# A change to a kernel

A Trainium2 kernel in Tile for eight cores. Each change is traced through the code before it is run; then its result is given, and at the end why.

## The inputs

From the reference program:

~~~python
kernel_name = 'mk_adj_preln_d1_adj_r2_b501fa'
_drawn_inputs = setup_float32
def setup_float32(seed: int=0):
    np.random.seed(seed)
    _w = jnp.asarray
    def _rec_inputs():
        import jax
        import jax.numpy as jnp
        _gk = jax.random.key(0)
        x = 7.22e-05 + 1 * jax.random.normal(jax.random.fold_in(_gk, 1), (4096, 512), jnp.float32)
        _w = (1.0 + jnp.arange(4096, dtype=jnp.float32)) ** (-0.5)
        _w = _w / _w.mean()
        _pij = jnp.clip(0.000488281 * _w[:, None] * _w[None, :], 0.0, 1.0)
        _a = jax.random.uniform(jax.random.fold_in(_gk, 2), (4096, 4096)) < _pij
        _af = _a.astype(jnp.float32)
        adj = _af
        return (x, adj)
    x, adj = _rec_inputs()
    def _L0_gnn_setup():
        import jax, jax.numpy as jnp
        import numpy as np
        N = 4096
        D = 512
        key = jax.random.key(0)
        ks = jax.random.split(key, 13)
        w_scale = 1.0 / np.sqrt(D)
        inp = {'query': jax.random.normal(ks[0], (N, D), dtype=jnp.float32), 'key': jax.random.normal(ks[1], (N, D), dtype=jnp.float32), 'value': jax.random.normal(ks[2], (N, D), dtype=jnp.float32), 'adj_matrix': jax.random.randint(ks[3], (N, N), 0, 2).astype(jnp.float32), 'Wq': jax.random.normal(ks[4], (D, D), dtype=jnp.float32) * w_scale, 'bq': jax.random.normal(ks[5], (D,), dtype=jnp.float32) * 0.01, 'Wk': jax.random.normal(ks[6], (D, D), dtype=jnp.float32) * w_scale, 'bk': jax.random.normal(ks[7], (D,), dtype=jnp.float32) * 0.01, 'Wv': jax.random.normal(ks[8], (D, D), dtype=jnp.float32) * w_scale, 'bv': jax.random.normal(ks[9], (D,), dtype=jnp.float32) * 0.01, 'Wm': jax.random.normal(ks[10], (D, D), dtype=jnp.float32) * w_scale, 'bm': jax.random.normal(ks[11], (D,), dtype=jnp.float32) * 0.01}
        return inp
    _L0_gnn_all = _L0_gnn_setup()
    _L0_gnn_in = {k: v for k, v in _L0_gnn_all.items() if k in ('key', 'value', 'Wq', 'bq', 'Wk', 'bk', 'Wv', 'bv', 'Wm', 'bm')}
    del _L0_gnn_all
    return {'x': x, 'adj': adj, 'L0_gnn_key': _L0_gnn_in['key'], 'L0_gnn_value': _L0_gnn_in['value'], 'L0_gnn_Wq': _L0_gnn_in['Wq'], 'L0_gnn_bq': _L0_gnn_in['bq'], 'L0_gnn_Wk': _L0_gnn_in['Wk'], 'L0_gnn_bk': _L0_gnn_in['bk'], 'L0_gnn_Wv': _L0_gnn_in['Wv'], 'L0_gnn_bv': _L0_gnn_in['bv'], 'L0_gnn_Wm': _L0_gnn_in['Wm'], 'L0_gnn_bm': _L0_gnn_in['bm']}
def setup_float32(seed=0):
    import zlib
    import numpy as np
    out = dict(_drawn_inputs(seed))
    spreads = {}
    factors = {'L0_gnn_bq': 62.074, 'L0_gnn_bk': 64.0, 'L0_gnn_bv': 7.201, 'L0_gnn_bm': 6.729}
    for name, (base, spread) in spreads.items():
        noise = np.random.default_rng([zlib.crc32(name.encode()), seed]).standard_normal(out[name].shape)
        drawn = base * np.exp(spread * noise) if base else spread * noise
        out[name] = jnp.asarray(drawn.astype(out[name].dtype))
    for name, factor in factors.items():
        out[name] = (out[name] * factor).astype(out[name].dtype)
    return out
def setup_inputs():
    return {k: jnp.asarray(v).astype(jnp.bfloat16) for k, v in setup_float32(0).items()}
~~~

## The kernel

This version passes the check below.

~~~python
from contextlib import ExitStack
import numpy as np
from concourse import mybir, bass
from concourse.masks import make_identity
BF = mybir.dt.bfloat16
F32 = mybir.dt.float32
I32 = mybir.dt.int32
ALU = mybir.AluOpType
ACT = mybir.ActivationFunctionType
AX = mybir.AxisListType
ENG = mybir.EngineType
N = 4096
D = 512
NT = 4
SC = 2e5 / 64.0
BIT30 = 0x40000000
BIGBITS = int(np.float32(2e14).view(np.int32))
GROUPS = [list(range(8))]
def input_shard_spec():
    ax = ("core_a", "core_b", "hbm")
    row = (ax, None)
    return {"x": row, "adj": row, "L0_gnn_key": row, "L0_gnn_value": row, "L0_gnn_Wm": row, "L0_gnn_Wk": (None, ax), "L0_gnn_bm": (ax,)}
def kernel(tc, ins, outs):
    nc = tc.nc
    x, adj, key, value = ins["x"], ins["adj"], ins["L0_gnn_key"], ins["L0_gnn_value"]
    Wq, Wk, Wv, Wm = (ins["L0_gnn_W" + c] for c in "qkvm")
    bq, bk, bv, bm = (ins["L0_gnn_b" + c] for c in "qkvm")
    out = outs[0]
    out_v = out[:, :].rearrange("(r t p) o -> t p r o", r=8, t=NT, p=128)
    with ExitStack() as es:
        pool = lambda name, bufs: es.enter_context(tc.sbuf_pool(name=name, bufs=bufs))
        ppool = lambda name, bufs: es.enter_context(tc.psum_pool(name=name, bufs=bufs))
        cst = pool("cst", 1)
        wp = pool("wp", 1)
        adjp = pool("adjp", 3)
        ttp = pool("ttp", 6)
        mkp = pool("mkp", 2)
        pp = pool("pp", 4)
        ptp = pool("ptp", 4)
        sm = pool("sm", 4)
        yp = pool("yp", 2)
        rcv = pool("rcv", 2)
        ps_s = ppool("ps_s", 2)
        ps_t = ppool("ps_t", 2)
        ps_y = ppool("ps_y", 2)
        def ctile(shape, dt, name):
            return cst.tile(shape, dt, name=name)
        wq = wp.tile([128, 4, D], BF, name="wq", tag="w0")
        wks = ctile([128, 4, 64], BF, "wks")
        wm = ctile([64, D], BF, "wm")
        xt = ctile([128, NT, D], BF, "xt")
        kin = wp.tile([128, 4, D], BF, name="kin", tag="w2")
        bqs = ctile([128, 4], BF, "bqs")
        bks = ctile([128, 4], BF, "bks")
        bvs = ctile([128, 4], BF, "bvs")
        bms = ctile([1, 64], BF, "bms")
        ident = ctile([128, 128], BF, "ident")
        ones = ctile([1, 128], BF, "ones")
        mhalf = ctile([128, NT], F32, "mhalf")
        adjt = {}
        for t in range(NT):
            adjt[t] = None
        def load_adj(t, eng):
            adjt[t] = adjp.tile([128, N], BF, name="adjt", tag="adjt")
            eng.dma_start(out=adjt[t][:], in_=adj[t * 128:(t + 1) * 128, :])
        kp = [ctile([128, 8, D], BF, "kp%d" % u) for u in range(4)]
        vp = [ctile([128, 8, D], BF, "vp%d" % u) for u in range(4)]
        bal = ctile([128, 8, 320], BF, "bal")
        aal = ctile([128, 8, 320], BF, "aal")
        apay = ctile([128, 320], BF, "apay")
        kpay = [ctile([128, D], BF, "kpay%d" % u) for u in range(4)]
        vpay = [ctile([128, D], BF, "vpay%d" % u) for u in range(4)]
        bpay = ctile([128, 320], BF, "bpay")
        w4 = lambda w: w[:, :].rearrange("(p ob) i -> p ob i", ob=4)
        b4 = lambda b: b[:].rearrange("(p ob) -> p ob", ob=4)
        r4 = lambda a: a[:, :].rearrange("(t p) d -> p t d", p=128)
        with tc.manual_schedule(engines={ENG.PE, ENG.SP, ENG.Pool, ENG.Activation, ENG.DVE}):
            wv = wp.tile([128, 4, D], BF, name="wv", tag="w3")
            vin = wp.tile([128, 4, D], BF, name="vin", tag="w1")
            nc.sync.dma_start(out=wq[:], in_=w4(Wq))
            nc.scalar.dma_start(out=wks[:], in_=w4(Wk))
            nc.sync.dma_start(out=xt[:, 0:2, :], in_=r4(x)[:, 0:2, :])
            nc.sync.dma_start(out=xt[:, 2:4, :], in_=r4(x)[:, 2:4, :])
            nc.sync.dma_start(out=kin[:], in_=r4(key))
            warm = vpay[3]
            nc.vector.memset(warm[:], 0.0)
            make_identity(nc, ident[:])
            nc.gpsimd.dma_start(out=bqs[:], in_=b4(bq))
            nc.gpsimd.dma_start(out=bks[:], in_=b4(bk))
            nc.gpsimd.dma_start(out=bvs[:], in_=b4(bv))
            nc.gpsimd.dma_start(out=bms[:], in_=bm[:].rearrange("(a o) -> a o", a=1))
            nc.vector.memset(ones[:], 1.0)
            nc.vector.memset(mhalf[:], -0.5)
            nc.vector.memset(bpay[:, 256:320], 0.0)
            nc.vector.memset(apay[:, 256:320], 0.0)
            psw_ = ps_s.tile([128, D], F32, name="pswarm", tag="pss")
            for i in range(7):
                nc.tensor.matmul(psw_[:], lhsT=warm[:, 0:128], rhs=warm[:], start=True, stop=True)
            st = ctile([128, NT, 6], F32, "st")
            mv = ctile([128, NT, 2], F32, "mv")
            ve = ctile([128, NT], F32, "ve")
            rstd = ctile([128, NT], F32, "rstd")
            nmr = ctile([128, NT], F32, "nmr")
            h = vpay
            hT = ctile([128, 4, NT * 128], BF, "hT")
            def ln_stats(t0):
                for t in (t0, t0 + 1):
                    nc.vector.bn_stats(out=st[:, t, :], in_=xt[:, t, :])
                for t in (t0, t0 + 1):
                    nc.vector.bn_aggr(out=mv[:, t, :], in_=st[:, t, :])
                sl = slice(t0, t0 + 2)
                nc.vector.tensor_scalar(out=ve[:, sl], in0=mv[:, sl, 1], scalar1=1e-5, scalar2=None, op0=ALU.add)
                nc.gpsimd.tensor_tensor(out=rstd[:, sl], in0=ve[:, sl], in1=mhalf[:, sl], op=ALU.pow)
            def ln_h(t0):
                sl = slice(t0, t0 + 2)
                nc.vector.scalar_tensor_tensor(out=nmr[:, sl], in0=mv[:, sl, 0], scalar=-1.0, in1=rstd[:, sl], op0=ALU.mult, op1=ALU.mult)
                for t in (t0, t0 + 1):
                    nc.vector.tensor_scalar(out=h[t][:], in0=xt[:, t, :], scalar1=rstd[:, t:t + 1], scalar2=nmr[:, t:t + 1], op0=ALU.mult, op1=ALU.add)
            qT = ctile([128, 4, NT * 128], BF, "qT")
            qb = ctile([128, 4], F32, "qb")
            qbs = ctile([128, 4], F32, "qbs")
            cc_ = ctile([128, 4], BF, "cc_")
            s_sb = ctile([128, NT], F32, "s_sb")
            c_sb = ctile([128, 1], F32, "c_sb")
            wmT = ctile([128, 4, 64], BF, "wmT")
            vcopy = nc.vector.tensor_copy
            acopy = nc.scalar.copy
            def a_slice():
                ps = ps_t.tile([128, 4, 64], F32, name="psA", tag="pst")
                for ib in range(4):
                    for ob in range(4):
                        nc.tensor.matmul(ps[:, ib, :], lhsT=wq[:, ob, ib * 128:(ib + 1) * 128], rhs=wks[:, ob, :], start=ob == 0, stop=ob == 3)
                pr = ps_y.tile([1, 64], F32, name="pqr", tag="psy")
                for ob in range(4):
                    nc.tensor.matmul(pr[:], lhsT=bqs[:, ob:ob + 1], rhs=wks[:, ob, :], start=ob == 0, stop=ob == 3)
                acopy(out=apay[:, 0:256].rearrange("p (a b) -> p a b", a=4), in_=ps[:])
                acopy(out=apay[0:1, 256:320], in_=pr[:])
            def key_T(u, evac):
                ps = ps_s.tile([128, 4, 128], BF, name="psk", tag="pss")
                for jb in range(4):
                    nc.tensor.transpose(ps[:, jb, :], kin[:, u, jb * 128:(jb + 1) * 128], ident[:])
                evac(out=kpay[u][:].rearrange("p (a b) -> p a b", a=4), in_=ps[:])
            def h_T(t):
                ps = ps_s.tile([128, 4, 128], BF, name="psh", tag="pss")
                for ib in range(4):
                    nc.tensor.transpose(ps[:, ib, :], h[t][:, ib * 128:(ib + 1) * 128], ident[:])
                nc.vector.tensor_scalar(out=hT[:, :, t * 128:(t + 1) * 128], in0=ps[:], scalar1=0.0, scalar2=None, op0=ALU.max)
            def small_cols():
                pc = ps_y.tile([128, 5], F32, name="pc", tag="psy")
                for ib in range(4):
                    for ob in range(4):
                        nc.tensor.matmul(pc[:, ib:ib + 1], lhsT=wq[:, ob, ib * 128:(ib + 1) * 128], rhs=bks[:, ob:ob + 1], start=ob == 0, stop=ob == 3)
                for ob in range(4):
                    nc.tensor.matmul(pc[:, 4:5], lhsT=bqs[:, ob:ob + 1].to_broadcast([128, 128]), rhs=bks[:, ob:ob + 1], start=ob == 0, stop=ob == 3)
                nc.vector.tensor_copy(out=cc_[:], in_=pc[:, 0:4])
                nc.vector.tensor_copy(out=c_sb[:], in_=pc[:, 4:5])
            def q_bias():
                pq = ps_y.tile([128, 4], F32, name="pq", tag="psy")
                for r in range(8):
                    hp = r % 2 * 64
                    nc.tensor.matmul(pq[hp:hp + 64, r // 2:r // 2 + 1], lhsT=aal[0:1, r, 256:320], rhs=ones[:, 0:1], start=True, stop=True)
                nc.vector.tensor_copy(out=qb[:], in_=pq[:])
                nc.vector.tensor_scalar(out=qbs[:], in0=pq[:], scalar1=SC, scalar2=None, op0=ALU.mult)
            def q_T(jb):
                ps = ps_t.tile([128, D], F32, name="psq", tag="pst")
                for ib in range(4):
                    nc.tensor.matmul(ps[:], lhsT=A[:, ib, jb * 128:(jb + 1) * 128], rhs=hT[:, ib, :], start=ib == 0, stop=ib == 3)
                if jb % 2:
                    nc.vector.tensor_scalar(out=qT[:, jb, :], in0=ps[:], scalar1=qb[:, jb:jb + 1], scalar2=SC, op0=ALU.add, op1=ALU.mult)
                else:
                    nc.scalar.activation(out=qT[:, jb, :], in_=ps[:], func=ACT.Identity, bias=qbs[:, jb:jb + 1], scale=SC)
            def s_cols():
                psn = ps_y.tile([128, NT], F32, name="psn", tag="psy")
                for t in range(NT):
                    for ib in range(4):
                        nc.tensor.matmul(psn[:, t:t + 1], lhsT=hT[:, ib, t * 128:(t + 1) * 128], rhs=cc_[:, ib:ib + 1], start=ib == 0, stop=ib == 3)
                nc.vector.tensor_scalar(out=s_sb[:], in0=psn[:], scalar1=c_sb[:], scalar2=SC, op0=ALU.add, op1=ALU.mult)
            def b_slice_T():
                ps = ps_t.tile([128, 4, 64], BF, name="psw", tag="pst")
                for eb in range(4):
                    nc.tensor.transpose(ps[:, eb, :], wm[:].rearrange("p (e f) -> p f e", f=4)[:, eb, :], ident[0:64, 0:64])
                acopy(out=wmT[:], in_=ps[:])
            def b_slice():
                psb = ps_t.tile([128, 4, 64], F32, name="psB", tag="pst")
                for db in range(4):
                    for eb in range(4):
                        nc.tensor.matmul(psb[:, db, :], lhsT=wv[:, eb, db * 128:(db + 1) * 128], rhs=wmT[:, eb, :], start=eb == 0, stop=eb == 3)
                pcr = ps_y.tile([1, 64], F32, name="pcr", tag="psy")
                for eb in range(4):
                    nc.tensor.matmul(pcr[:], lhsT=bvs[:, eb:eb + 1], rhs=wmT[:, eb, :], start=eb == 0, stop=eb == 3)
                acopy(out=bpay[:, 0:256].rearrange("p (a b) -> p a b", a=4), in_=psb[:])
                nc.vector.tensor_tensor(out=bpay[0:1, 256:320], in0=pcr[:], in1=bms[:], op=ALU.add)
            def val_T(mb):
                ps = ps_t.tile([128, 4, 128], BF, name="psv", tag="pst")
                for db in range(4):
                    nc.tensor.transpose(ps[:, db, :], vin[:, mb, db * 128:(db + 1) * 128], ident[:])
                acopy(out=valT[:, :, mb * 128:(mb + 1) * 128], in_=ps[:])
            def v_block(mb):
                ps = ps_t.tile([128, 8, 64], F32, name="psV", tag="pst")
                for db in range(4):
                    nc.tensor.matmul(ps[:], lhsT=valT[:, db, mb * 128:(mb + 1) * 128], rhs=bal[:, :, db * 64:(db + 1) * 64], start=db == 0, stop=False)
                nc.tensor.matmul(ps[:], lhsT=ones[:], rhs=bal[0:1, :, 256:320], start=False, stop=True)
                acopy(out=vpay[mb][:].rearrange("p (a b) -> p a b", a=8), in_=ps[:])
            tts, mxs, nms, prs, rss, ypss, pts = {}, {}, {}, {}, {}, {}, {}
            def S(t, u):
                ps = ps_s.tile([128, 1024], F32, name="pss", tag="pss")
                for hf in range(2):
                    for jb in range(4):
                        nc.tensor.matmul(ps[:, hf * 512:(hf + 1) * 512], lhsT=qT[:, jb, t * 128:(t + 1) * 128], rhs=kp[u][:, hf * 4:hf * 4 + 4, jb * 128:(jb + 1) * 128], start=jb == 0, stop=jb == 3)
                tt = ttp.tile([128, 1024], F32, name="tt", tag="tt")
                tts[t, u] = tt
                if u == 0:
                    mxs[t] = sm.tile([128, 4], F32, name="mx", tag="mx")
                av = adjt[t][:].rearrange("p (r u c) -> p r u c", r=8, u=4)[:, :, u, :]
                nc.vector.scalar_tensor_tensor(out=tt[:].rearrange("p (r c) -> p r c", r=8), in0=ps[:].rearrange("p (r c) -> p r c", r=8), scalar=s_sb[:, t:t + 1], in1=av, op0=ALU.add, op1=ALU.mult)
                mk = mkp.tile([128, 1024], F32, name="mk", tag="mk")
                nc.vector.tensor_scalar(out=mk[:].bitcast(I32), in0=tt[:].bitcast(I32), scalar1=BIT30, scalar2=BIGBITS, op0=ALU.bitwise_and, op1=ALU.bitwise_xor)
                nc.vector.tensor_tensor_reduce(out=tt[:], in0=tt[:], in1=mk[:], scale=0.5e-5, scalar=-3.0e38, op0=ALU.subtract, op1=ALU.max, accum_out=mxs[t][:, u:u + 1])
                if u == 3:
                    nms[t] = sm.tile([128, 1], F32, name="nm", tag="nm")
                    nc.vector.tensor_reduce(out=nms[t][:], in_=mxs[t][:], axis=AX.X, op=ALU.max, negate=True)
                    rss[t] = sm.tile([128, 4], F32, name="rs", tag="rs")
            def E(t, w):
                p = pp.tile([128, 1024], BF, name="p", tag="p")
                prs[t, w] = p
                nc.scalar.activation(out=p[:], in_=tts[t, w][:], func=ACT.Exp, bias=nms[t][:], scale=1.0, accum_out=rss[t][:, w:w + 1])
            def T(t, u, evac=None):
                ps = ps_t.tile([128, 8, 128], BF, name="psp", tag="pst")
                for b in range(8):
                    nc.tensor.transpose(ps[:, b, :], prs[t, u][:, b * 128:(b + 1) * 128], ident[:])
                pt = ptp.tile([128, 8, 128], BF, name="pt", tag="pt")
                pts[t, u] = pt
                (evac or acopy)(out=pt[:], in_=ps[:])
            def PV(t, u, c0=0, c1=D):
                if u == 0:
                    ypss[t, c0] = ps_y.tile([128, c1 - c0], F32, name="yps", tag="psy")
                for b in range(8):
                    nc.tensor.matmul(ypss[t, c0][:], lhsT=pts[t, u][:, b, :], rhs=vp[u][:, b, c0:c1], start=u == 0 and b == 0, stop=u == 3 and b == 7)
            def recip(t):
                ssum = sm.tile([128, 1], F32, name="ssum", tag="ssum")
                nc.vector.reduce_sum(out=ssum[:], in_=rss[t][:], axis=AX.X)
                r = sm.tile([128, 1], F32, name="r", tag="r")
                nc.vector.reciprocal(out=r[:], in_=ssum[:])
                return r
            def F(t):
                r = recip(t)
                mine = yp.tile([128, D], BF, name="mine", tag="mine")
                nc.vector.scalar_tensor_tensor(out=mine[:], in0=ypss[t, 0][:], scalar=r[:], in1=xt[:, t, :], op0=ALU.mult, op1=ALU.add)
                every = rcv.tile([128, 8, D], BF, name="every", tag="every")
                with tc.collective(replica_groups=GROUPS, shared_outs=[every[:]], sems=1) as cc:
                    (recv,) = cc.sems
                    cc.remote_dma_broadcast_einops(every[:], mine[:], remote_sem=recv, repeat="R p f -> S p R f")
                    cc.wait_inc(recv, 16, acquire=[every[:]])
                nc.sync.dma_start(out=out_v[t], in_=every[:])
            with tc.collective(replica_groups=GROUPS, shared_outs=[k[:] for k in kp + vp] + [bal[:], aal[:]], sems=10) as cc:
                def send(dst, src, i):
                    cc.remote_dma_broadcast_einops(dst[:], src[:], remote_sem=cc.sems[i], repeat="R p f -> S p R f")
                    cc.wait_inc(cc.sems[i], 16, acquire=[dst[:]])
                a_slice()
                send(aal, apay, 9)
                nc.gpsimd.dma_start(out=wv[:], in_=w4(Wv))
                nc.gpsimd.dma_start(out=wm[:], in_=Wm[:, :])
                ln_stats(0)
                small_cols()
                ln_stats(2)
                ln_h(0)
                for u in range(4):
                    key_T(u, acopy)
                h_T(0)
                h_T(1)
                send(kp[0], kpay[0], 0)
                nc.gpsimd.dma_start(out=vin[:], in_=r4(value))
                ln_h(2)
                h_T(2)
                h_T(3)
                A = wp.tile([128, 4, D], BF, name="A", tag="w2")
                for g in range(2):
                    src = aal[:, g * 4:g * 4 + 4, 0:256].rearrange("p r (i j) -> p i r j", i=4)
                    dst = A[:, :, g * 256:g * 256 + 256].rearrange("p i (r j) -> p i r j", r=4)
                    vcopy(out=dst, in_=src)
                q_bias()
                q_T(0)
                q_T(1)
                b_slice_T()
                q_T(2)
                b_slice()
                q_T(3)
                s_cols()
                send(bal, bpay, 4)
                send(kp[1], kpay[1], 1)
                load_adj(0, nc.gpsimd)
                send(kp[2], kpay[2], 2)
                send(kp[3], kpay[3], 3)
                load_adj(1, nc.gpsimd)
                S(0, 0)
                valT = wp.tile([128, 4, D], BF, name="valT", tag="w0")
                def V(u):
                    v_block(u)
                    send(vp[u], vpay[u], 5 + u)
                val_T(0)
                val_T(1)
                V(0)
                val_T(2)
                V(1)
                val_T(3)
                V(2)
                load_adj(2, nc.gpsimd)
                S(0, 1)
                V(3)
                S(0, 2)
                S(0, 3)
            S(1, 0)
            E(0, 0)
            E(0, 1)
            S(1, 1)
            T(0, 0)
            E(0, 2)
            load_adj(3, nc.sync)
            S(1, 2)
            T(0, 1)
            E(0, 3)
            PV(0, 0)
            S(1, 3)
            T(0, 2)
            PV(0, 1)
            S(2, 0)
            T(0, 3)
            E(1, 0)
            PV(0, 2)
            S(2, 1)
            E(1, 1)
            PV(0, 3)
            F(0)
            T(1, 0)
            E(1, 2)
            S(2, 2)
            T(1, 1)
            E(1, 3)
            PV(1, 0)
            S(2, 3)
            T(1, 2)
            PV(1, 1)
            S(3, 0)
            T(1, 3)
            E(2, 0)
            PV(1, 2)
            S(3, 1)
            E(2, 1)
            PV(1, 3)
            F(1)
            T(2, 0)
            E(2, 2)
            S(3, 2)
            T(2, 1)
            E(2, 3)
            PV(2, 0)
            S(3, 3)
            T(2, 2)
            PV(2, 1)
            T(2, 3)
            E(3, 0)
            PV(2, 2)
            PV(2, 3)
            E(3, 1)
            E(3, 2)
            E(3, 3)
            F(2)
            every = rcv.tile([128, 8 * D], BF, name="every", tag="every")
            cuts = [(0, 256), (256, 384), (384, 512)]
            ev = [every[:, 8 * a:8 * b].rearrange("p (r f) -> p r f", r=8) for a, b in cuts]
            with tc.collective(replica_groups=GROUPS, shared_outs=[every[:]], sems=3) as cc:
                T(3, 0, vcopy)
                T(3, 1, vcopy)
                PV(3, 0, 0, 256)
                T(3, 2, vcopy)
                PV(3, 1, 0, 256)
                T(3, 3, vcopy)
                PV(3, 2, 0, 256)
                PV(3, 3, 0, 256)
                r = recip(3)
                mine = yp.tile([128, D], BF, name="mine", tag="mine")
                for c, (c0, c1) in enumerate(cuts):
                    if c:
                        for u in range(4):
                            PV(3, u, c0, c1)
                    nc.vector.scalar_tensor_tensor(out=mine[:, c0:c1], in0=ypss[3, c0][:], scalar=r[:], in1=xt[:, 3, c0:c1], op0=ALU.mult, op1=ALU.add)
                    cc.remote_dma_broadcast_einops(ev[c], mine[:, c0:c1], remote_sem=cc.sems[c], repeat="R p f -> S p R f")
                    cc.wait_inc(cc.sems[c], 16, acquire=[ev[c]])
                    nc.sync.dma_start(out=out_v[3][:, :, c0:c1], in_=ev[c])
~~~

## The check

Each version is built for the chip and then run in the instruction-level simulator with its race detector on. The run must end, and the outputs must be finite and agree with the reference within bounds. A version can fail by a data race, a semaphore race, a deadlock, NaN or inf, wrong values, a read of memory that it has not written, or a refusal by the build. The simulator fills memory that was never written with NaN and refuses most reads of bytes that still belong to an earlier tile. Tile gives a tile its slot at its first write; tiles of one tag take their slots in the order in which the code first writes them, while other ready work may be reordered; a deadlock over slots is found when the kernel is built.

## Change 1, to the kernel above

~~~diff
--- before.py
+++ after.py
@@ -56,7 +56,6 @@
         bms = ctile([1, 64], BF, "bms")
         ident = ctile([128, 128], BF, "ident")
         ones = ctile([1, 128], BF, "ones")
-        mhalf = ctile([128, NT], F32, "mhalf")
         adjt = {}
         for t in range(NT):
             adjt[t] = None
@@ -77,30 +76,22 @@
         with tc.manual_schedule(engines={ENG.PE, ENG.SP, ENG.Pool, ENG.Activation, ENG.DVE}):
             wv = wp.tile([128, 4, D], BF, name="wv", tag="w3")
             vin = wp.tile([128, 4, D], BF, name="vin", tag="w1")
-            nc.sync.dma_start(out=wq[:], in_=w4(Wq))
-            nc.scalar.dma_start(out=wks[:], in_=w4(Wk))
-            nc.sync.dma_start(out=xt[:, 0:2, :], in_=r4(x)[:, 0:2, :])
-            nc.sync.dma_start(out=xt[:, 2:4, :], in_=r4(x)[:, 2:4, :])
-            nc.sync.dma_start(out=kin[:], in_=r4(key))
-            warm = vpay[3]
-            nc.vector.memset(warm[:], 0.0)
-            make_identity(nc, ident[:])
-            nc.gpsimd.dma_start(out=bqs[:], in_=b4(bq))
-            nc.gpsimd.dma_start(out=bks[:], in_=b4(bk))
-            nc.gpsimd.dma_start(out=bvs[:], in_=b4(bv))
-            nc.gpsimd.dma_start(out=bms[:], in_=bm[:].rearrange("(a o) -> a o", a=1))
+            for dst, src in ((wq[:], w4(Wq)), (xt[:, 0:2, :], r4(x)[:, 0:2, :]), (xt[:, 2:4, :], r4(x)[:, 2:4, :]), (kin[:], r4(key))):
+                nc.sync.dma_start(out=dst, in_=src)
+            for dst, src in ((wks[:], w4(Wk)), (bqs[:], b4(bq)), (bks[:], b4(bk)), (bvs[:], b4(bv)), (bms[:], bm[:].rearrange("(a o) -> a o", a=1))):
+                nc.scalar.dma_start(out=dst, in_=src)
+            hot = vpay[3]
+            nc.vector.memset(hot[:], 0.0)
             nc.vector.memset(ones[:], 1.0)
-            nc.vector.memset(mhalf[:], -0.5)
             nc.vector.memset(bpay[:, 256:320], 0.0)
             nc.vector.memset(apay[:, 256:320], 0.0)
-            psw_ = ps_s.tile([128, D], F32, name="pswarm", tag="pss")
-            for i in range(7):
-                nc.tensor.matmul(psw_[:], lhsT=warm[:, 0:128], rhs=warm[:], start=True, stop=True)
+            def warm(n):
+                ps = ps_s.tile([128, D], F32, name="pswarm", tag="pss")
+                for i in range(n):
+                    nc.tensor.matmul(ps[:], lhsT=hot[:, 0:128], rhs=hot[:], start=True, stop=True)
             st = ctile([128, NT, 6], F32, "st")
             mv = ctile([128, NT, 2], F32, "mv")
-            ve = ctile([128, NT], F32, "ve")
             rstd = ctile([128, NT], F32, "rstd")
-            nmr = ctile([128, NT], F32, "nmr")
             h = vpay
             hT = ctile([128, 4, NT * 128], BF, "hT")
             def ln_stats(t0):
@@ -109,13 +100,10 @@
                 for t in (t0, t0 + 1):
                     nc.vector.bn_aggr(out=mv[:, t, :], in_=st[:, t, :])
                 sl = slice(t0, t0 + 2)
-                nc.vector.tensor_scalar(out=ve[:, sl], in0=mv[:, sl, 1], scalar1=1e-5, scalar2=None, op0=ALU.add)
-                nc.gpsimd.tensor_tensor(out=rstd[:, sl], in0=ve[:, sl], in1=mhalf[:, sl], op=ALU.pow)
+                nc.gpsimd.tensor_scalar(out=rstd[:, sl], in0=mv[:, sl, 1], scalar1=1e-5, scalar2=-0.5, op0=ALU.add, op1=ALU.pow)
             def ln_h(t0):
-                sl = slice(t0, t0 + 2)
-                nc.vector.scalar_tensor_tensor(out=nmr[:, sl], in0=mv[:, sl, 0], scalar=-1.0, in1=rstd[:, sl], op0=ALU.mult, op1=ALU.mult)
                 for t in (t0, t0 + 1):
-                    nc.vector.tensor_scalar(out=h[t][:], in0=xt[:, t, :], scalar1=rstd[:, t:t + 1], scalar2=nmr[:, t:t + 1], op0=ALU.mult, op1=ALU.add)
+                    nc.vector.tensor_scalar(out=h[t][:], in0=xt[:, t, :], scalar1=mv[:, t, 0:1], scalar2=rstd[:, t:t + 1], op0=ALU.subtract, op1=ALU.mult)
             qT = ctile([128, 4, NT * 128], BF, "qT")
             qb = ctile([128, 4], F32, "qb")
             qbs = ctile([128, 4], F32, "qbs")
@@ -161,14 +149,15 @@
                     nc.tensor.matmul(pq[hp:hp + 64, r // 2:r // 2 + 1], lhsT=aal[0:1, r, 256:320], rhs=ones[:, 0:1], start=True, stop=True)
                 nc.vector.tensor_copy(out=qb[:], in_=pq[:])
                 nc.vector.tensor_scalar(out=qbs[:], in0=pq[:], scalar1=SC, scalar2=None, op0=ALU.mult)
-            def q_T(jb):
-                ps = ps_t.tile([128, D], F32, name="psq", tag="pst")
-                for ib in range(4):
-                    nc.tensor.matmul(ps[:], lhsT=A[:, ib, jb * 128:(jb + 1) * 128], rhs=hT[:, ib, :], start=ib == 0, stop=ib == 3)
-                if jb % 2:
-                    nc.vector.tensor_scalar(out=qT[:, jb, :], in0=ps[:], scalar1=qb[:, jb:jb + 1], scalar2=SC, op0=ALU.add, op1=ALU.mult)
-                else:
-                    nc.scalar.activation(out=qT[:, jb, :], in_=ps[:], func=ACT.Identity, bias=qbs[:, jb:jb + 1], scale=SC)
+            def q_T(n0, n1):
+                for jb in range(4):
+                    ps = ps_t.tile([128, n1 - n0], F32, name="psq", tag="pst")
+                    for ib in range(4):
+                        nc.tensor.matmul(ps[:], lhsT=A[:, ib, jb * 128:(jb + 1) * 128], rhs=hT[:, ib, n0:n1], start=ib == 0, stop=ib == 3)
+                    if jb % 2:
+                        nc.vector.tensor_scalar(out=qT[:, jb, n0:n1], in0=ps[:], scalar1=qb[:, jb:jb + 1], scalar2=SC, op0=ALU.add, op1=ALU.mult)
+                    else:
+                        nc.scalar.activation(out=qT[:, jb, n0:n1], in_=ps[:], func=ACT.Identity, bias=qbs[:, jb:jb + 1], scale=SC)
             def s_cols():
                 psn = ps_y.tile([128, NT], F32, name="psn", tag="psy")
                 for t in range(NT):
@@ -176,12 +165,12 @@
                         nc.tensor.matmul(psn[:, t:t + 1], lhsT=hT[:, ib, t * 128:(t + 1) * 128], rhs=cc_[:, ib:ib + 1], start=ib == 0, stop=ib == 3)
                 nc.vector.tensor_scalar(out=s_sb[:], in0=psn[:], scalar1=c_sb[:], scalar2=SC, op0=ALU.add, op1=ALU.mult)
             def b_slice_T():
-                ps = ps_t.tile([128, 4, 64], BF, name="psw", tag="pst")
+                ps = ps_s.tile([128, 4, 64], BF, name="psw", tag="pss")
                 for eb in range(4):
                     nc.tensor.transpose(ps[:, eb, :], wm[:].rearrange("p (e f) -> p f e", f=4)[:, eb, :], ident[0:64, 0:64])
                 acopy(out=wmT[:], in_=ps[:])
             def b_slice():
-                psb = ps_t.tile([128, 4, 64], F32, name="psB", tag="pst")
+                psb = ps_s.tile([128, 4, 64], F32, name="psB", tag="pss")
                 for db in range(4):
                     for eb in range(4):
                         nc.tensor.matmul(psb[:, db, :], lhsT=wv[:, eb, db * 128:(db + 1) * 128], rhs=wmT[:, eb, :], start=eb == 0, stop=eb == 3)
@@ -253,46 +242,47 @@
                     cc.wait_inc(recv, 16, acquire=[every[:]])
                 nc.sync.dma_start(out=out_v[t], in_=every[:])
             with tc.collective(replica_groups=GROUPS, shared_outs=[k[:] for k in kp + vp] + [bal[:], aal[:]], sems=10) as cc:
+                make_identity(nc, ident[:])
                 def send(dst, src, i):
                     cc.remote_dma_broadcast_einops(dst[:], src[:], remote_sem=cc.sems[i], repeat="R p f -> S p R f")
                     cc.wait_inc(cc.sems[i], 16, acquire=[dst[:]])
+                warm(7)
                 a_slice()
                 send(aal, apay, 9)
-                nc.gpsimd.dma_start(out=wv[:], in_=w4(Wv))
-                nc.gpsimd.dma_start(out=wm[:], in_=Wm[:, :])
+                nc.scalar.dma_start(out=wv[:], in_=w4(Wv))
+                nc.scalar.dma_start(out=wm[:], in_=Wm[:, :])
+                small_cols()
+                warm(7)
                 ln_stats(0)
-                small_cols()
                 ln_stats(2)
                 ln_h(0)
                 for u in range(4):
                     key_T(u, acopy)
                 h_T(0)
                 h_T(1)
+                ln_h(2)
                 send(kp[0], kpay[0], 0)
-                nc.gpsimd.dma_start(out=vin[:], in_=r4(value))
-                ln_h(2)
-                h_T(2)
-                h_T(3)
+                nc.scalar.dma_start(out=vin[:], in_=r4(value))
                 A = wp.tile([128, 4, D], BF, name="A", tag="w2")
                 for g in range(2):
                     src = aal[:, g * 4:g * 4 + 4, 0:256].rearrange("p r (i j) -> p i r j", i=4)
                     dst = A[:, :, g * 256:g * 256 + 256].rearrange("p i (r j) -> p i r j", r=4)
                     vcopy(out=dst, in_=src)
                 q_bias()
-                q_T(0)
-                q_T(1)
+                h_T(2)
+                h_T(3)
+                q_T(0, 256)
                 b_slice_T()
-                q_T(2)
+                s_cols()
                 b_slice()
-                q_T(3)
-                s_cols()
+                load_adj(0, nc.scalar)
                 send(bal, bpay, 4)
                 send(kp[1], kpay[1], 1)
-                load_adj(0, nc.gpsimd)
                 send(kp[2], kpay[2], 2)
                 send(kp[3], kpay[3], 3)
                 load_adj(1, nc.gpsimd)
                 S(0, 0)
+                q_T(256, 512)
                 valT = wp.tile([128, 4, D], BF, name="valT", tag="w0")
                 def V(u):
                     v_block(u)
@@ -305,8 +295,8 @@
                 val_T(3)
                 V(2)
                 load_adj(2, nc.gpsimd)
+                V(3)
                 S(0, 1)
-                V(3)
                 S(0, 2)
                 S(0, 3)
             S(1, 0)
~~~

### Trace

1. The hunks, in order.
 - `mhalf` is dropped; `ve` and `nmr` go later (SBUF `cst`).
 - Startup DMAs regroup: `wq`, `xt`, `kin` on SP; `wks`, `bqs`, `bks`, `bvs`, `bms` on ACT. `warm` the tile becomes `hot` (`vpay[3]`); `warm(n)` becomes a function over tag `pss`.
 - `ln_stats` computes `rstd` in one GpSimd op; `ln_h` uses subtract then mult.
 - `q_T(n0, n1)` loops over four `jb` for a column range, tag `pst`.
 - `psw` and `psB` move from `pst` to `pss`.
 - Inside the first collective: `make_identity` and `warm(7)` enter; `wv`, `wm`, `vin`, `adjt[0]` loads go to ACT; `small_cols`, `ln_h(2)`, `h_T(2)`, `h_T(3)`, `s_cols` move; a second `warm(7)`; `q_T(256, 512)` follows `S(0, 0)`.
 - `V(3)` moves before `S(0, 1)`.

2. Startup DMAs. Does any moved load cast or transpose, which HWDGE does not do? `setup_inputs` gives bfloat16 for every input and all destinations are BF, so there is no cast. `bms` is [1, 64] from `bm[:].rearrange("(a o) -> a o", a=1)`, shape unchanged. The Trainium skill, on DMA, ties cast and accumulate to GpSimd; plain copies go from SP or ACT. `bqs` and `bks` are written before `a_slice` and `small_cols` read them, in code order, so Tile records the dependence. Closed.

3. `hot` and `vpay[3]`. `hot` is zeroed on DVE before both `warm(7)` calls. `h = vpay`, so `ln_h(2)` at t=3 overwrites `vpay[3]`. Could the second `warm(7)` read normalized data or NaN? In the code it stands before `ln_stats(0)`, and `ln_h(2)` comes after, so the write waits on the matmul reads. The PSUM result has no reader in any case. Each call takes a `pss` tile: slots 0 and 1, followed by `key_T(0)` in slot 0 and `key_T(1)` in slot 1. The writer of the old and new tile is PE both times, so no other engine must release them. The `pss` size is set by `[128, 1024]` F32, 4 KiB or two banks; 2 slots make 4 banks, `pst` 2, `psy` 2: eight in all, as the pool has. Closed.

4. Layer norm. `rstd = (var + 1e-5) ** -0.5` from `scalar1=1e-5, scalar2=-0.5, op0=ALU.add, op1=ALU.pow`. The input `mv[:, sl, 1]` is [128, 2] strided in SBUF, the output [128, 2] F32 in SBUF: GpSimd touches no PSUM. The old code already used `ALU.pow` on GpSimd, with the exponent in a tensor; now it is an immediate, and no printed line or rule speaks against two immediates. `ln_h` gives `(x - mv[:, t, 0:1]) * rstd[:, t:t+1]`, the same algebra as `x*rstd - mean*rstd`. Both pointer scalars are F32, meeting the one-dtype rule the Trainium skill gives for VectorE scalars. Do leftovers of `ve`, `nmr` or `mhalf` remain? Their only readers were the replaced lines. Differences are fp32 rounding before the bf16 store. Closed for values, with a small residue because the softmax scale `SC` is large.

5. `make_identity` inside the collective. First reader of `ident` is `key_T(0)`, after `a_slice`, `send`, `small_cols` and layer-norm lines. The write precedes it in code and Tile supplies the wait. It comes ahead of `send(aal, apay, 9)`, and depends on nothing remote. Closed by the order of the two lines.

6. Can Pool stall in a cycle? Suppose the wait of `send(aal, ...)` holds Pool until all eight cores have sent. Each core's send needs `apay`: PE `a_slice`, ACT copies and the DVE memset, with inputs from `wq`, `wks` and `bqs`. None of those needs a later Pool op. Then Pool does the two pows; DVE's `ln_h(0)` waits on the first of them. `small_cols` on DVE now comes before `ln_stats(0)`, needing only PE, `wq`, `bqs` and `bks`. `send(kp[0], ...)` needs the `key_T(0)` copy on ACT. No cycle.

7. The `A` and `hT` stretch. `A` reuses `w2` from `kin`; the last `kin` reads are the four `key_T` calls, before it. DVE order: `ln_h(2)`, two copies into `A`, `q_bias` evacuations, `h_T(2)`, `h_T(3)`, then q evacuations. PE order: `h_T(0)`, `h_T(1)`, `q_bias`, `h_T(2)`, `h_T(3)`, `q_T(0, 256)`. The orders agree, so `pss` slots turn over: six transpose tiles (key 2, 3, h 0 to 3) each wait on an earlier evacuation. `q_bias` reads `aal`, already acquired. Closed.

8. `q_T(0, 256)`. For jb=0 ps is [128, 256] F32, 1 KiB, one bank; matmul N=256; output `qT[:, 0, 0:256]` via ACT with `qbs`; jb=1 on DVE with `qb`; jb=2 reuses jb=0's slot; jb=3 jb=1's. `hT[:, ib, 0:256]` comes from `h_T(0)` and `h_T(1)`. The call with 256, 512 uses `h_T(2)` and `h_T(3)`. Together all 512 columns for all four jb are written. Is any read before that? `S(0, *)` reads columns 0:128, `S(1, *)` 128:256, `S(2, *)` from 256, and the second call stands well ahead. Closed by `q_T(256, 512)` directly after `S(0, 0)`.

9. `s_cols` before the second q half: it reads all of `hT`, and `h_T(2)`, `h_T(3)` are above it; `cc_` and `c_sb` come from `small_cols`. `psy` order becomes pqr, pc, pq, psn, pcr; each is evacuated by ACT or DVE in the same order as PE fills it. pcr's bank waits for pq, evacuated by DVE earlier. Closed.

10. `psw` and `psB` in `pss`: after `h_T(2)` and `h_T(3)`, whose readers are DVE ops. `psw` takes the slot of `h_T(2)`, `psB` that of `h_T(3)`; `S(0, 0)` then takes `psw`'s slot, freed by ACT's `wmT` copy. ACT order is q jb0, jb2, `wmT`, `bpay`, the adj load. `b_slice` needs `wv`, `wm`, loaded on ACT earlier with no wait on a later op. Closed.

11. `S(0, 0)` then `q_T(256, 512)`: PE waits for `kp[0]` from all cores, each sent before `S(0, 0)` in code and without any `V`. DVE's S chain needs `adjt[0]`, issued on ACT before `send(bal, ...)` and free of slot waits (first of three `adjt` slots). The jb=1 evacuation follows that chain on DVE, and jb=3's follows it; `val_T(0)` is the next to write `pst`. `valT` takes `w0`, last read as `wq` in `small_cols`. No loop back to an earlier op.

12. `V(3)` before `S(0, 1)`: needs `val_T(3)` and `bal`, both earlier; `vpay[3]` was last read by `h_T(3)`. `vp[3]` is first used in `PV(0, 3)`, much later. `adjt[3]` on SP still waits for the four `S(0, u)` reads of slot 0, which remain above it. Closed.

13. Weighing. The riskiest new accesses are the split of `qT`, closed by `q_T(256, 512)` standing ahead of `S(2, 0)`, and the second `warm(7)`'s reads of `vpay[3]` as `hot`, closed by both warm calls preceding `ln_h(2)`. The residue is a builder objection to the GpSimd op with two immediates, or to `make_identity` inside the collective; nothing printed supports either. The forecast is a pass.

Verdict before the run: it passes the check (chance of passing: 86 in 100).

### Result

The version was refused by the build.

~~~text
AssertionError: tensor_scalar on nc.gpsimd: op0=add and op1=pow must each be one of bypass, add, subtract, mult, max, min, is_equal, is_gt, is_ge, is_le, is_lt, the Pool engine's TENSOR_SCALAR op set (neuron-cc: NCC_IXCG966 "Instruction engine check failed (Pool)"; a bit-vector op pair is a Vector-engine-only form there, NCC_IBIR766). not_equal and the bit-vector ops run on nc.vector.tensor_scalar; divide, pow, mod and abs_max on neither engine's tensor_scalar
~~~

## Trying a fix

The build refuses `tensor_scalar` on `nc.gpsimd` with `op0=add` and `op1=pow`: `pow` is outside the listed Pool set, and the message excludes it from the Vector engine's `tensor_scalar` too. The only such line is the new one in `ln_stats`, `op0=ALU.add, op1=ALU.pow`. Step 4 took the old `ALU.pow` on GpSimd as evidence, but that was a `tensor_tensor`, which passed the build; two immediates are not the objection. The change folded two instructions into one and dropped the exponent tile. A repair must supply `var + 1e-5` and raise it by a form that is accepted: the VectorE add into `ve`, then GpSimd `tensor_tensor` against `mhalf`. Moving the folded op to `nc.vector` would be refused as well. No other printed line uses `pow`, and the new `ln_h` uses subtract and mult on VectorE.

~~~diff
--- before.py
+++ after.py
@@ -57,4 +57,5 @@
         ident = ctile([128, 128], BF, "ident")
         ones = ctile([1, 128], BF, "ones")
+        mhalf = ctile([128, NT], F32, "mhalf")
         adjt = {}
         for t in range(NT):
@@ -84,4 +85,5 @@
             nc.vector.memset(hot[:], 0.0)
             nc.vector.memset(ones[:], 1.0)
+            nc.vector.memset(mhalf[:], -0.5)
             nc.vector.memset(bpay[:, 256:320], 0.0)
             nc.vector.memset(apay[:, 256:320], 0.0)
@@ -92,4 +94,5 @@
             st = ctile([128, NT, 6], F32, "st")
             mv = ctile([128, NT, 2], F32, "mv")
+            ve = ctile([128, NT], F32, "ve")
             rstd = ctile([128, NT], F32, "rstd")
             h = vpay
@@ -101,5 +104,6 @@
                     nc.vector.bn_aggr(out=mv[:, t, :], in_=st[:, t, :])
                 sl = slice(t0, t0 + 2)
-                nc.gpsimd.tensor_scalar(out=rstd[:, sl], in0=mv[:, sl, 1], scalar1=1e-5, scalar2=-0.5, op0=ALU.add, op1=ALU.pow)
+                nc.vector.tensor_scalar(out=ve[:, sl], in0=mv[:, sl, 1], scalar1=1e-5, scalar2=None, op0=ALU.add)
+                nc.gpsimd.tensor_tensor(out=rstd[:, sl], in0=ve[:, sl], in1=mhalf[:, sl], op=ALU.pow)
             def ln_h(t0):
                 for t in (t0, t0 + 1):
~~~

The restored pair is what the passing version built, so the refusal goes. `ve` and `mhalf` are 16 bytes per partition each and stood in `cst` before. `mhalf` is written before both `ln_stats` calls, and the added DVE op waits only for `bn_aggr`, so no cycle arises. The refusal came at build, so the moved sends, loads and PSUM tiles have not been run; a race or a slot deadlock there, or rounding in `ln_h`, is the remaining risk. A pass is likely. Chance of passing: 85 in 100.

The patched version passed the check.

The run confirms that the refusal is gone and that the whole patched version passes; it was not run on a chip. The patch cures the fault. It gives up the single-instruction `rstd` and the removal of `mhalf` and `ve`, and puts two small adds back on VectorE. The message admits `add` in a GpSimd `tensor_scalar`, so the add could probably stay on GpSimd; that was not tried.

## Why change 1 failed

The rule that decides the case comes from the message: the build holds each op of a GpSimd `tensor_scalar` to a fixed set for that instruction. The refusal comes while the instruction is being built, at `ln_stats(0)`, the first of the two calls that create it; no data, semaphore or slot takes part. Before the change, the exponent stood in a tensor and the power was a `tensor_tensor`, an instruction that the build accepts with that op.

On a chip. The build refuses this version, so no program exists and nothing reaches a chip.

The trace in hindsight. Step 4 went wrong. It said "The old code already used `ALU.pow` on GpSimd, with the exponent in a tensor; now it is an immediate, and no printed line or rule speaks against two immediates." It assumed that an op allowed in `tensor_tensor` is allowed in `tensor_scalar`, and so closed on the absence of a rule. Step 13 came back to this instruction as a residue but blamed the two immediates; the message objects to the op. The printed kernel gave a hint: it filled `mhalf`, a whole tile of a constant, only to supply the exponent as a tensor, and kept the add as a separate VectorE op. The op set itself is printed nowhere before the message.

Step 2 was wrong in the wording of its question: it lists transpose among the things that HWDGE does not do, while the Trainium skill's page on DMA makes the plain DMA transpose HWDGE only and ties cast and accumulate to GpSimd. None of the moved loads casts or transposes, so its finding stands. Step 6 worked from a supposition that does not hold, that the wait of `send` holds Pool. `cc.wait_inc` here executes nothing by default; this core's later accesses to the acquired buffer wait. Its finding of no cycle does not suffer. The patched version passed with the rest of the change in place, so no second fault showed.

To carry over. When a change writes an op in a new instruction form, as when it folds a GpSimd `tensor_tensor` with a constant tile into a `tensor_scalar`, check every op against the set for that instruction on that engine; `pow` in `tensor_tensor` gives no licence for `pow` in `tensor_scalar`, on GpSimd or on VectorE.
